# A change to a kernel

A Trainium2 kernel in Tile. Each change is traced through the code before it is run; then its result is given, and at the end why.

## The inputs

From the reference program:

~~~python
kernel_name = 'mk_prb_d2_jaxref_r8_d4d57d'
~~~

The reference program's inputs, by name, type and shape:

~~~text
L0_attn_X: float32 [8, 256, 128]
L0_attn_ln_g: float32 [128]
L0_attn_ln_b: float32 [128]
L0_attn_W_up1: float32 [256, 128]
L0_attn_conv_w: float32 [256, 1, 4]
L0_attn_conv_b: float32 [256]
L0_attn_W_ll: float32 [288, 256]
L0_attn_b_ll: float32 [288]
L0_attn_A_log: float32 [256, 16]
L0_attn_W_up2: float32 [256, 128]
L0_attn_W_down: float32 [128, 256]
L0_attn_b_down: float32 [128]
L0_ffn_Wr: float32 [128, 8]
L0_ffn_W1: float32 [8, 128, 512]
L0_ffn_b1: float32 [8, 512]
L0_ffn_W2: float32 [8, 512, 128]
L0_ffn_b2: float32 [8, 128]
L1_attn_Wq: float32 [8, 16, 16]
L1_attn_Wk: float32 [8, 16, 16]
L1_attn_Wv: float32 [8, 16, 16]
L1_attn_W1: float32 [128, 128]
L1_attn_W2: float32 [128, 128]
L1_attn_gn_w: float32 [128]
L1_attn_gn_b: float32 [128]
L1_ffn_Wr: float32 [128, 16]
L1_ffn_br: float32 [16]
L1_ffn_W1: float32 [16, 128, 512]
L1_ffn_b1: float32 [16, 512]
L1_ffn_W2: float32 [16, 512, 128]
L1_ffn_b2: float32 [16, 128]
~~~

## The kernel

This version passes the check below. Parts that the changes do not touch are left out, as marked.

~~~python
from contextlib import ExitStack
import concourse.bass as bass
import concourse.tile as tile
from concourse import mybir
from concourse.masks import make_identity
from concourse._compat import with_exitstack
F32 = mybir.dt.float32
I32 = mybir.dt.int32
BF16 = mybir.dt.bfloat16
AF = mybir.ActivationFunctionType
ALU = mybir.AluOpType
AX = mybir.AxisListType
PSUM = bass.MemoryType.PSUM
P = 128
NB = 8
L = 256
NT = NB * L
NC = NT // P
DM = 128
D = 256
ND = D // P
N = 16
K = 4
E0 = 8
CAP = 512
NS = CAP // P
DI = 512
NH = DI // P
E1 = 16
HEADS = 8
HD = DM // HEADS
EPS = 1e-5
BLK = 512
NBLK = NT // BLK
NG = 4
EXP_LN = 6
PADL = L + K - 1
SB = 3
BK = 64
T1 = 2 * NT // P + E1 - 1
ROW1 = DM + 2
WB = DI + NH * DM + NH
@with_exitstack
def block_kernel(ctx: ExitStack, tc: tile.TileContext, a: dict, out: bass.AP):
    nc = tc.nc
    def bc(ap, axis, n):
        shape = list(ap.shape)
        shape.insert(axis, n)
        return ap.unsqueeze(axis).to_broadcast(shape)
    const = ctx.enter_context(tc.tile_pool(name="const", bufs=1))
    dram = ctx.enter_context(tc.tile_pool(name="dram", bufs=1, space=bass.MemoryType.DRAM))
    xn_d = dram.tile([NT, DM + E0], F32, name="xn_d")
    acc_d = dram.tile([NT, DM], F32, name="acc_d")
    xs_d = dram.tile([T1 * P, ROW1], F32, name="xs_d")
    C_d = dram.tile([NB, N * L], F32, name="C_d")
    y_d = dram.tile([2 * NT + T1 * P, DM], F32, name="y_d")
    ident = const.tile([P, P], F32, name="ident")
    make_identity(nc, ident)
    ones = const.tile([P, P], F32, name="ones")
    nc.gpsimd.memset(ones, 1.0)
    triu = const.tile([P, P], F32, name="triu")
# ... lines 62 to 65 left out
    eye = const.tile([P, BK], F32, name="eye")
# ... lines 67 to 69 left out
    ones_b = const.tile([P, P], BF16, name="ones_b")
    nc.vector.tensor_copy(ones_b, ones)
    triu_b = const.tile([P, P], BF16, name="triu_b")
    nc.vector.tensor_copy(triu_b, triu)
    eps_t = const.tile([P, 1], F32, name="eps_t")
    nc.gpsimd.memset(eps_t, EPS)
    iota_i = const.tile([P, P], I32, name="iota_i")
    nc.gpsimd.iota(iota_i, pattern=[[1, P]], base=0, channel_multiplier=0)
    iota_f = const.tile([P, P], F32, name="iota_f")
    nc.vector.tensor_copy(iota_f, iota_i)
    tok_i = const.tile([P, 2, NC], I32, name="tok_i")
    nc.gpsimd.iota(tok_i[:, 0, :], pattern=[[0, NC]], base=0, channel_multiplier=NC)
    nc.gpsimd.iota(tok_i[:, 1, :], pattern=[[1, NC]], base=0, channel_multiplier=0)
    tok_f = const.tile([P, 2, NC], F32, name="tok_f")
    nc.vector.tensor_copy(tok_f, tok_i)
    runs = const.tile([P, E0, NC], F32, name="runs")
    nc.gpsimd.memset(runs, 1.0)
    nc.gpsimd.memset(runs[:, :, 0:1], 0.0)
    runs1 = const.tile([P, E1, NC], F32, name="runs1")
    nc.gpsimd.memset(runs1, 1.0)
    nc.gpsimd.memset(runs1[:, :, 0:1], 0.0)
    zrow = const.tile([P, DM + 1], F32, name="zrow")
    nc.gpsimd.memset(zrow, 0.0)
    free_i = const.tile([P, T1], I32, name="free_i")
# ... lines 94 to 96 left out
    rev_i = const.tile([P, E1], I32, name="rev_i")
    nc.gpsimd.iota(rev_i, pattern=[[-1, E1]], base=E1, channel_multiplier=0)
    rev_f = const.tile([P, E1], F32, name="rev_f")
    nc.vector.tensor_copy(rev_f, rev_i)
    def load(name, shape, src=None, pool=const):
        t = pool.tile(shape, F32, name=name + "_sb")
        tf = t.rearrange("p a b -> p (a b)") if src is not None and len(src.shape) < len(shape) else t
        nc.sync.dma_start(tf, a[name] if src is None else src)
        return t
    mid = ctx.enter_context(tc.tile_pool(name="mid", bufs=1))
    ypr = mid.tile([P, NC, DM], F32, name="ypr")
    def order(i, j):
        tc.add_manual_dep(
            i.ins, j.ins.name,
            mybir.DependencyInfo(mybir.DependencyClass.NoSync, mybir.DependencyReason.DATA),
            reason="order",
        )
    def after_all(i, *groups):
        for g in groups:
            for j in g:
                tc.add_manual_dep(
                    i.ins, j.ins.name,
                    mybir.DependencyInfo(mybir.DependencyClass.Sync, mybir.DependencyReason.DATA),
                    reason="rows by index",
                )
    with ExitStack() as l0:
        ET = mybir.EngineType
        l0.enter_context(tc.manual_schedule(engines={ET.PE, ET.Activation, ET.DVE, ET.Pool}))
        main = l0.enter_context(tc.tile_pool(name="main", bufs=1))
        ps_u = l0.enter_context(tc.tile_pool(name="ps_u", bufs=2, space=PSUM))
        ps_y = l0.enter_context(tc.tile_pool(name="ps_y", bufs=1, space=PSUM))
        ps_m = l0.enter_context(tc.tile_pool(name="ps_m", bufs=3, space=PSUM))
        def bank(name, shape):
            return ps_m.tile(shape, F32, name=name, tag="m")
        def exp_and_ln():
            nc.scalar.add_instruction(
                mybir.InstLoadActFuncSet(
                    name=nc.get_next_instruction_name(), act_func_set_id=EXP_LN, ins=[], outs=[]
                )
            )
        dg = main.tile([P, ND, N, P], F32, name="dg")
        sc = main.tile([P, E0, NC], F32, name="sc")
        XnT = main.tile([P, NB, PADL], F32, name="XnT")
        wcv = main.tile([P, K, D], F32, name="wcv")
        An = main.tile([P, ND, N], F32, name="An")
        rA = main.tile([P, ND, N], F32, name="rA")
        def load0(*args):
            return load(*args, pool=main)
        x = main.tile([P, NC, DM], F32, name="x", tag="c8")
        xv = a["x"].rearrange("(c p) d -> p c d", p=P)
# ... lines 147 to 150 left out
        conv_w = main.tile([P, K, D], F32, name="conv_w", tag="Cb", bufs=3)
# ... lines 152 to 158 left out
        conv_b = load0("conv_b", [P, ND])
        NK = (1 << SB) - 1
        bits = main.tile([P, 30 // SB, NK], I32, name="bits")
# ... lines 162 to 164 left out
        )
        wup2 = load0("wup2", [P, D])
        wll = load0("wll", [P, ND, D + 2 * N], a["wll"].rearrange("(c p) e -> p c e", p=P))
        bll_d = load0("bll_d", [P, ND])
        bll_bc = load0("bll_bc", [2 * N, 1])
        bdown = load0("bdown", [P, DM], a["bdown"].partition_broadcast(P))
        b1_0 = load0("b1_0", [P, E0, NH])
        wdown = load0("wdown", [P, ND, DM], a["wdown"].rearrange("(c p) e -> p c e", p=P))
        b2x = load0("b2x", [P, BLK])
        iota_c = main.tile([P, P, NC], BF16, name="iota_c")
        st = main.tile([P, NC, 6], F32, name="st")
        mv = main.tile([P, NC, 2], F32, name="mv")
        sd = main.tile([P, NC], F32, name="sd")
# ... lines 178 to 181 left out
        for c in range(NC):
            if c == 8:
                nc.vector.tensor_scalar(An, An, -1.0, None, ALU.mult)
                nc.vector.reciprocal(rA, An)
            nc.vector.bn_stats(st[:, c, :], x[:, c, :])
            nc.vector.bn_aggr(mv[:, c, :], st[:, c, :])
        nc.scalar.activation(sd, mv[:, :, 1], AF.Sqrt, bias=eps_t)
        for dc in range(ND):
            for n in range(0, N, 4):
                nc.gpsimd.tensor_tensor(
                    dg[:, dc, n : n + 4], bc(ident, 1, 4), bc(rA[:, dc, n : n + 4], 2, P), ALU.mult
                )
        nc.gpsimd.tensor_tensor(wcv, bc(wup1, 1, K), conv_w, ALU.mult)
        rs = main.tile([P, NC], F32, name="rs")
        nc.vector.reciprocal(rs, sd)
        vi = main.tile([P, NC], F32, name="vi")
        nc.vector.tensor_mul(vi, mv[:, :, 1], rs)
        nc.vector.tensor_mul(vi, vi, rs)
        nc.scalar.activation(vi, vi, AF.Sqrt, bias=eps_t)
        nm = main.tile([P, NC], F32, name="nm")
        nc.vector.scalar_tensor_tensor(nm, mv[:, :, 0], -1.0, rs, ALU.mult, ALU.mult)
        xn = main.tile([P, NC, DM], F32, name="xn", tag="d8")
        xh = main.tile([P, NC, DM], F32, name="xh", tag="a8")
        def normalize(c):
            nc.vector.tensor_scalar(
                xn[:, c, :], x[:, c, :], mv[:, c, 0:1], rs[:, c : c + 1], ALU.subtract, ALU.mult
            )
        normalize(0)
        nc.vector.reciprocal(vi, vi)
        rv = main.tile([P, NC], F32, name="rv")
        nc.vector.tensor_mul(rv, rs, vi)
        nc.vector.tensor_mul(nm, nm, vi)
        xnT = main.tile([P, NT], F32, name="xnT", tag="b8")
        pts = {}
        def transposes(h, lo, src, nm_):
            if lo == 0:
                pts[h, nm_] = ps_u.tile([P, 8, P], F32, name=f"pt_{nm_}{h}", tag="u")
            for j in range(lo, lo + 4):
                nc.tensor.transpose(pts[h, nm_][:, j, :], src[:, 8 * h + j, :], ident)
# ... lines 221 to 241 left out
        xn_dv = xn_d.rearrange("(p c) d -> p c d", p=P)
        nc.sync.dma_start(xn_dv[:, :, 0:DM], xn)
        xm = {}
        gate, delta, xT, BT = {}, {}, {}, {}
        def front(q):
            cols = slice(q * BLK, (q + 1) * BLK)
            win = slice(2 * q, 2 * q + 2)
            xq = main.tile([P, ND, BLK], F32, name=f"xm{q}", tag="xm")
            gq = main.tile([P, ND, BLK], F32, name=f"gate{q}", tag="gate", bufs=2)
            xm[q], gate[q] = xq, gq
            for dc in range(ND):
                pu = bank(f"pu{dc}_{q}", [P, BLK])
                for k in range(K):
                    nc.tensor.matmul(
                        pu, wcv[:, k, dc * P : (dc + 1) * P], XnT[:, win, k : k + L],
                        start=(k == 0), stop=(k == K - 1),
                    )
                    if k == 1:
                        yield
                nc.scalar.activation(
                    xq[:, dc, :], pu, AF.Silu if q == 0 else AF.Identity,
                    bias=conv_b[:, dc : dc + 1],
                )
                yield
            for dc in range(ND):
                pg = bank(f"pg{dc}_{q}", [P, BLK])
                nc.tensor.matmul(
                    pg, wup2[:, dc * P : (dc + 1) * P], XnT[:, win, K - 1 :], start=True, stop=True
                )
                if q == 0:
                    nc.scalar.activation(gq[:, dc, :], pg, AF.Silu)
                else:
                    nc.scalar.copy(gq[:, dc, :], pg)
            yield
            if q:
                for t in (xq, gq):
                    f = t.rearrange("p d l -> p (d l)")
                    nc.scalar.activation(f, f, AF.Silu)
            exp_and_ln()
            dq = main.tile([P, ND, BLK], F32, name=f"delta{q}", tag="delta", bufs=2)
            z = main.tile([P, ND, BLK], F32, name=f"z{q}", tag="z")
            w = main.tile([P, ND, BLK], F32, name=f"w{q}", tag="w")
            delta[q] = dq
            for dc in range(ND):
                pd = bank(f"pd{dc}_{q}", [P, BLK])
                for kc in range(ND):
# ... lines 288 to 301 left out
            BC = main.tile([2 * N, BLK], F32, name=f"BC{q}", tag="BC")
# ... lines 303 to 310 left out
            BTq = main.tile([P, 8, N + 2], F32, name=f"BT{q}", tag="BT", bufs=2)
# ... lines 312 to 322 left out
            for i in range(2):
# ... lines 324 to 331 left out
                xTb = main.tile([P, 2, D], F32, name=f"xT{b}", tag="xT", bufs=3)
                xSb = main.tile([P, 2, D], F32, name=f"xS{b}", tag="xS", bufs=3)
# ... lines 334 to 342 left out
        thr = main.tile([P, E0], I32, name="thr")
        XgT = {}
        idx = main.tile([P, E0, NS], I32, name="idx")
        gs = main.tile([P, E0, NS], F32, name="gs")
        GT = main.tile([P, P], F32, name="GT")
        jl = main.tile([P, E0, NC], BF16, name="jl")
        jh = main.tile([P, E0, NC], F32, name="jh")
        def small(name, dt=F32, **kw):
            return main.tile([P, E0, NC], dt, name=name, **kw)
        def search():
            for i in range(30 // SB):
                cand = main.tile([P, NK, E0], I32, name=f"cand{i}", tag="cand", bufs=2)
# ... lines 355 to 357 left out
                ge = main.tile([P, NK, E0, NC], BF16, name=f"ge{i}", tag="ge")
# ... lines 359 to 361 left out
                cp = main.tile([P, NK, E0], BF16, name=f"cp{i}", tag="cp", bufs=2)
# ... lines 363 to 370 left out
                keep = main.tile([P, NK, E0], I32, name=f"keep{i}", tag="keep", bufs=2)
                nc.vector.tensor_scalar(keep, pc, CAP - 0.5, None, ALU.is_ge)
                m = main.tile([P, E0], I32, name=f"m{i}", tag="m", bufs=2)
# ... lines 374 to 378 left out
            def before(v, inc, tag):
                pp = bank(f"pp_{tag}", [P, E0, NC])
                ppf = pp.rearrange("p e c -> p (e c)")
                nc.tensor.matmul(ppf, triu, v.rearrange("p e c -> p (e c)"), start=True, stop=False)
                nc.tensor.matmul(ppf, ones, inc.rearrange("p e c -> p (e c)"), start=False, stop=True)
                return pp
            def runs_before(v, tag):
                inc = small(f"inc_{tag}", tag="inc")
                nc.vector.tensor_tensor_scan(
                    inc.rearrange("p e c -> p (e c)"), runs.rearrange("p e c -> p (e c)"),
                    v.rearrange("p e c -> p (e c)"), 0.0, ALU.mult, ALU.add,
                )
                nc.vector.tensor_sub(inc, inc, v)
                return inc
# ... lines 393 to 397 left out
            cgt = main.tile([P, E0], F32, name="cgt")
# ... lines 399 to 404 left out
            room = main.tile([P, E0], F32, name="room")
            nc.vector.tensor_scalar(room, pc, -1.0, float(CAP), ALU.mult, ALU.add)
            fit = small("fit", tag="fit")
            nc.vector.tensor_tensor(fit, pe, bc(room, 2, NC), ALU.is_lt)
            nc.vector.tensor_mul(fit, fit, eq)
            nc.vector.tensor_add(gt, gt, fit)
            inc = runs_before(gt, "sel")
            G = main.tile([P, NC, E0], F32, name="G")
            nc.vector.tensor_mul(G.rearrange("p c e -> p e c"), gt, sc)
            slot = small("slot")
            nc.vector.tensor_scalar(slot, gt, -4096.0, 4096.0, ALU.mult, ALU.add)
            yield
            pp = before(gt, inc, "sel")
            pg = bank("pG", [P, P])
            nc.tensor.transpose(pg, G.rearrange("p c e -> p (c e)"), ident)
            nc.scalar.copy(GT, pg)
            yield
            nc.vector.tensor_add(slot, slot, pp)
            slot_i = small("slot_i", I32, tag="fit")
            nc.vector.tensor_copy(slot_i, slot)
            half_i = small("half_i", I32, tag="eq")
            nc.vector.tensor_scalar(half_i, slot_i, 7, None, ALU.logical_shift_right)
# ... lines 427 to 429 left out
        def select(e):
            ol = main.tile([P, P, NC], BF16, name=f"ol{e}", tag="ol")
            nc.vector.tensor_tensor(ol, iota_c, bc(jl[:, e, :], 1, P), ALU.is_equal)
            oh = main.tile([P, NC, NS], F32, name=f"oh{e}", tag="oh")
# ... lines 434 to 436 left out
            rr = main.tile([P, NC, 2, NS], BF16, name=f"rr{e}", tag="rr")
# ... lines 438 to 446 left out
            tk = main.tile([P, NS], F32, name=f"tk{e}", tag="tk", bufs=2)
# ... lines 448 to 450 left out
            xg = main.tile([P, NS, DM + E0], F32, name=f"xg{e}", tag="xg", bufs=2)
# ... lines 452 to 462 left out
            if e % 4 == 0:
                XgT[e // 4] = main.tile(
# ... lines 465 to 470 left out
        def scatter(e, s, oc):
            i = nc.gpsimd.indirect_dma_start(
                out=acc_d,
                out_offset=bass.IndirectOffsetOnAxis(ap=idx[:, e, s : s + 1], axis=0),
                in_=oc, in_offset=None, compute_op=ALU.add,
            )
            if s:
                tc.declare_no_dep(
                    i.ins, group=f"added{e}", reason="an expert's rows are all different"
                )
            after_all(i, acc0, added[4 * (e - 1) : 4 * e] if e else [])
            tc.add_to_no_dep_group(f"added{e}", i.ins)
            added.append(i)
        def experts():
            w12 = {}
            def weights(e):
                w1 = main.tile([P, DI], F32, name=f"w1_{e}", tag="w1", bufs=2)
                nc.sync.dma_start(w1, a["w1_0"][e])
                w2 = main.tile([P, NH, DM], F32, name=f"w2_{e}", tag="w2", bufs=2)
                nc.sync.dma_start(w2, a["w2_0"][e].rearrange("(c p) m -> p c m", p=P))
                w12[e] = w1, w2
            weights(0)
            late = None
            for e in range(E0):
                if e + 1 < E0:
                    weights(e + 1)
                w1, w2 = w12[e]
                ht = main.tile([P, NH, CAP], F32, name=f"ht{e}", tag=("c8", "d8")[e % 2])
                ph = {}
                for hc in range(NH):
                    ph[hc] = bank(f"ph{e}_{hc}", [P, CAP])
                    nc.tensor.matmul(
                        ph[hc], w1[:, hc * P : (hc + 1) * P], XgT[e // 4][:, e % 4, :],
                        start=True, stop=True,
                    )
                    if hc == 1:
                        if late is not None:
                            scatter(*late)
                            late = None
                        yield
                    if hc > 1:
                        for j in (hc - 2,) if hc == 2 else (1, 2, 3):
                            nc.scalar.activation(
                                ht[:, j, :], ph[j], AF.Gelu, bias=b1_0[:, e, j : j + 1]
                            )
                exp_and_ln()
                yield
                for s in range(NS):
                    po = bank(f"po{e}_{s}", [P, DM])
                    for hc in range(NH):
                        nc.tensor.matmul(
                            po, ht[:, hc, s * P : (s + 1) * P], w2[:, hc, :],
                            start=(hc == 0), stop=(hc == NH - 1),
                        )
                    oc = main.tile([P, DM], F32, name=f"oc{e}_{s}", tag="oc", bufs=4)
                    nc.scalar.activation(oc, po, AF.Copy, scale=gs[:, e, s : s + 1])
                    if late is not None:
                        scatter(*late)
                    late = e, s, oc
                    yield
            scatter(*late)
            yield
        units = [(b, g, dc) for b in range(NB) for g in range(N // NG) for dc in range(ND)]
        PER = len(units) // NB
        Bd, Cb, pys, U, ab, hh = {}, {}, {}, {}, {}, {}
        def spread_c(b, g):
            t = main.tile([P, NG, L], F32, name=f"Cb{b}_{g}", tag="Cb", bufs=3)
            nc.sync.dma_start(
                t.rearrange("p n l -> p (n l)"),
                C_d[b, g * NG * L : (g + 1) * NG * L].partition_broadcast(P),
            )
            Cb[b, g] = t
        def spread_b(b, g):
            t = main.tile([P, 4, 2, BK], F32, name=f"Bd{b}_{g}", tag="Bd", bufs=2)
            j = 4 * (b % 2)
            for i in range(2):
                w = slice(2 * i, 2 * i + 2)
                nc.gpsimd.tensor_tensor(
                    t[:, w], eye.unsqueeze(1).unsqueeze(1).to_broadcast([P, 2, 2, BK]),
                    bc(BT[b // 2][:, j + 2 * i : j + 2 * i + 2, NG * g + 2 : NG * g + 4], 3, BK),
                    ALU.mult,
                )
            Bd[b, g] = t
        def x_times_b(k):
            b, g, dc = units[k]
            U[k] = ps_u.tile([P, NG, L], F32, name=f"u{k}", tag="u")
            for c in range(2):
                for half in range(2):
                    for r in range(2):
                        rows = slice(r * BK, (r + 1) * BK)
                        t0 = c * P + half * BK
                        nc.tensor.matmul(
                            U[k][:, 2 * r : 2 * r + 2, t0 : t0 + BK],
                            xT[b][r ^ half][rows, c, dc * P : (dc + 1) * P],
                            Bd[b, g][rows, 2 * c + half], start=True, stop=True,
                        )
        def decays(k):
            b, g, dc = units[k]
            ab[k] = main.tile([P, NG, L], F32, name=f"ab{k}", tag="ab", bufs=3)
            for n in range(NG):
                nc.scalar.activation(
                    ab[k][:, n, :], delta[b // 2][:, dc, (b % 2) * L : (b % 2 + 1) * L], AF.Exp,
                    scale=An[:, dc, g * NG + n : g * NG + n + 1],
                )
        def steps(k):
            hh[k] = main.tile([P, NG, L], F32, name=f"h{k}", tag="h", bufs=4)
            nc.vector.scalar_tensor_tensor(U[k], ab[k], -1.0, U[k], ALU.add, ALU.mult)
            nc.vector.memset(ab[k][:, :, 0:1], 0.0)
            hf, af, uf = (t.rearrange("p n l -> p (n l)") for t in (hh[k], ab[k], U[k]))
            return nc.vector.tensor_tensor_scan(hf, af, uf, 0.0, ALU.mult, ALU.add)
        def times_c(k, w):
            b, g, dc = units[k]
            nc.gpsimd.tensor_mul(hh[k][:, w], hh[k][:, w], Cb[b, g][:, w])
        def sums(k):
            b, g, dc = units[k]
            if g == 0 and dc == 0:
                pys[b] = ps_y.tile([P, ND, L], F32, name=f"py{b}", tag="y")
            for n in range(NG):
                nc.tensor.matmul(
                    pys[b][:, dc, :], dg[:, dc, g * NG + n, :], hh[k][:, n, :],
                    start=(g == 0 and dc == 0 and n == 0),
                    stop=(k % PER == PER - 1 and n == NG - 1),
                )
        def gated(b):
            t = gate[b // 2][:, :, (b % 2) * L : (b % 2 + 1) * L]
            nc.vector.tensor_mul(t, pys[b], t)
        def down(b):
            po = bank(f"pyo{b}", [P, 2, DM])
            for c in range(2):
                for d in range(ND):
                    t0 = (b % 2) * L + c * P
                    nc.tensor.matmul(
                        po[:, c, :], gate[b // 2][:, d, t0 : t0 + P], wdown[:, d, :],
                        start=(d == 0), stop=False,
                    )
                rows = slice(32 * (b // 2), 32 * (b // 2) + 32)
                cc = 2 * (b % 2) + c
                nc.tensor.matmul(
                    po[:, c, :], GT[rows, :], b2x[rows, cc * DM : (cc + 1) * DM],
                    start=False, stop=True,
                )
            nc.scalar.copy(ypr[:, 2 * b : 2 * b + 2, :], po)
        pl = bank("pl", [P, NC, E0])
        for c in range(NC):
            nc.tensor.matmul(
                pl[:, c, :], xnT[:, c * P : (c + 1) * P], wr0, start=True, stop=True
            )
        mx = main.tile([P, NC], F32, name="mx")
        nc.vector.tensor_reduce(mx, pl, AX.X, ALU.max)
        ex = main.tile([P, NC, E0], F32, name="ex")
# ... lines 621 to 623 left out
        sm = main.tile([P, NC], F32, name="sm")
# ... lines 625 to 633 left out
        for i, _ in enumerate(front(0)):
# ... lines 635 to 639 left out
        for _ in range(2):
# ... lines 641 to 643 left out
        def base():
            for h in range(4):
                t = x[:, 4 * h : 4 * h + 4, :]
                nc.gpsimd.tensor_add(t, t, xn[:, 4 * h : 4 * h + 4, :])
                yield
                nc.gpsimd.tensor_add(t, t, bc(bdown, 1, 4))
                yield
            acc0.append(nc.sync.dma_start(acc_d.rearrange("(p c) d -> p c d", p=P), x))
        acc0 = []
        running = [find, base()]
        START = {0: [front, 1], 15: [front, 2], 31: [front, 3]}
        SEL0 = None
        LATE = 40
        chosen = 0
        work = experts()
        for k in range(len(units) + 4):
            if k in START:
                f, q = START[k]
                running.insert(0, f(q))
            if k < len(units):
                b, g, dc = units[k]
                scanned = steps(k)
            if 1 <= k <= len(units):
                if k < LATE:
                    times_c(k - 1, slice(0, NG))
                else:
                    times_c(k - 1, slice(0, NG // 2))
                    next(work, None)
                    times_c(k - 1, slice(NG // 2, NG))
            if k + 1 < len(units):
                x_times_b(k + 1)
            if 2 <= k < len(units) + 2:
                sums(k - 2)
            if k + 2 < len(units):
                decays(k + 2)
                if dc == 0 and k + 2 < len(units):
                    spread_c(*units[k + 2][0:2])
                    spread_b(*units[k + 2][0:2])
            if k >= PER + 1 and (k - 1) % PER == 0:
                gated((k - 1) // PER - 1)
            if k >= PER + 3 and (k - 3) % PER == 0:
                down((k - 3) // PER - 1)
            for t in list(running):
                if next(t, 0) == 0:
                    running.remove(t)
                    if t is find:
                        SEL0 = k + 1
            if SEL0 is not None and k >= SEL0 and (k - SEL0) % 3 == 0 and chosen < E0:
                t = select(chosen)
                next(t)
                running.append(t)
                chosen += 1
            if 0 in XgT:
                next(work, None)
            if k == 20:
                i = nc.sync.dma_start(xs_v[:, :, 0 : DM + 1], bc(zrow, 1, T1))
                after_all(i, [scanned])
                unused.append(i)
# ... lines 702 to 706 left out
        for _ in work:
# ... lines 708 to 712 left out
    l1.enter_context(tc.manual_schedule(engines={ET.PE, ET.Activation, ET.DVE}))
    main = l1.enter_context(tc.tile_pool(name="main1", bufs=1))
    work = l1.enter_context(tc.tile_pool(name="work1", bufs=2))
    ps_a = l1.enter_context(tc.tile_pool(name="ps_a", bufs=6, space=PSUM))
    ps_r = l1.enter_context(tc.tile_pool(name="ps_r", bufs=2, space=PSUM))
    def bank1(name, shape):
        return ps_a.tile(shape, F32, name=name, tag="a")
    x1 = main.tile([P, NC, DM], F32, name="x1")
# ... lines 721 to 736 left out
    vz = [main.tile([P, 4, HEADS, 2 * HD], F32, name=f"vz{i}") for i in range(2)]
    for t in vz:
        nc.gpsimd.memset(t, 0.0)
    xk = main.tile([P, NC, 2, ROW1], F32, name="xk")
# ... lines 741 to 746 left out
    st = main.tile([P, NC, 6], F32, name="st1")
    mv = main.tile([P, NC, 2], F32, name="mv1")
    sd = main.tile([P, NC], F32, name="sd1")
    rs = main.tile([P, NC], F32, name="rs1")
    xnT = main.tile([P, NT], F32, name="xn1T")
    pw = bank1("pw", [P, P])
    nc.tensor.matmul(pw, wvT, cen, start=True, stop=True)
    wv = const.tile([P, P], F32, name="wv")
# ... lines 755 to 757 left out
    def deviation(q):
        qs = quarter[q]
        nc.vector.tensor_add(x1[:, qs, :], x1[:, qs, :], ypr[:, qs, :])
        for c in range(4 * q, 4 * q + 4):
            nc.vector.bn_stats(st[:, c, :], x1[:, c, :])
        for c in range(4 * q, 4 * q + 4):
            nc.vector.bn_aggr(mv[:, c, :], st[:, c, :])
        nc.scalar.activation(sd[:, qs], mv[:, qs, 1], AF.Sqrt, bias=eps_t)
    def normal(q):
        qs = quarter[q]
        nc.vector.reciprocal(rs[:, qs], sd[:, qs])
        pt = bank1(f"pt1_{q}", [P, BLK])
        for c in range(4 * q, 4 * q + 4):
            nc.vector.tensor_scalar(
                xn[:, c, :], x1[:, c, :], mv[:, c, 0:1], rs[:, c : c + 1],
                ALU.subtract, ALU.mult,
            )
        for j in range(4):
            nc.tensor.transpose(pt[:, j * P : (j + 1) * P], xn[:, 4 * q + j, :], ident)
        nc.scalar.copy(xnT[:, q * BLK : (q + 1) * BLK], pt)
    def logits(q):
        for c in range(4 * q, 4 * q + 4):
            nc.tensor.matmul(
                pl[:, c, :], xnT[:, c * P : (c + 1) * P], wr1, start=True, stop=True
            )
# ... lines 783 to 790 left out
    decay = main.tile([P, HEADS, 3 * P], F32, name="decay_sb")
# ... lines 792 to 794 left out
    def project_qk(q, g):
        for nm, w in (("q", wq[g]), ("k", wk[g])):
            t = main.tile([P, BLK], F32, name=f"{nm}T{g}_{q}", tag=f"{nm}T{g}", bufs=2)
            pq = bank1(f"p{nm}{g}_{q}", [P, BLK])
            nc.tensor.matmul(pq, w, xnT[:, q * BLK : (q + 1) * BLK], start=True, stop=True)
            nc.scalar.copy(t, pq)
            qk[q, nm, g] = t
    def project_v(q):
        pv = bank1(f"pv{q}", [P, 4, DM])
        for j in range(4):
            c = 4 * q + j
            nc.tensor.matmul(pv[:, j, :], xnT[:, c * P : (c + 1) * P], wv, start=True, stop=True)
        for g in range(2):
            nc.scalar.copy(
                vz[q % 2].rearrange("p c (i g) e -> p c i g e", g=2)[:, :, :, g, g * HD : (g + 1) * HD],
                pv.rearrange("p c (i g e) -> p c i g e", g=2, e=HD)[:, :, :, g, :],
            )
    for g in range(2):
        project_qk(0, g)
    pr = main.tile([P, NC, E1], F32, name="pr")
    nc.vector.tensor_add(pr, pl, bc(br1, 1, NC))
    mx = main.tile([P, NC], F32, name="mx1")
# ... lines 817 to 819 left out
    sm = main.tile([P, NC], F32, name="sm1")
# ... lines 821 to 824 left out
    sg = main.tile([P, NT], F32, name="sg")
    for q in range(NBLK):
        pg = bank1(f"pgl{q}", [P, BLK])
# ... lines 828 to 830 left out
    left = main.tile([P, NC, E1], F32, name="left")
    hits = []
    for k in range(2):
# ... lines 834 to 836 left out
        hit = main.tile([P, NC, E1], F32, name=f"hit{k}")
# ... lines 838 to 844 left out
    mark = main.tile([P, E1, NC], F32, name="mark")
# ... lines 846 to 848 left out
    mark_b = main.tile([P, E1, NC], BF16, name="mark_b")
    nc.vector.tensor_copy(mark_b, mark)
    inc = main.tile([P, E1, NC], F32, name="inc1")
# ... lines 852 to 855 left out
    last_b = main.tile([P, E1], BF16, name="last_b")
    nc.vector.tensor_copy(last_b, inc[:, :, NC - 1])
    exc_b = main.tile([P, E1, NC], BF16, name="exc_b")
# ... lines 859 to 861 left out
    pp = bank1("pp1", [P, E1, NC])
# ... lines 863 to 865 left out
    tl_i = main.tile([P, E1], I32, name="tl_i")
    nc.vector.tensor_scalar(tl_i, pn, float(P - 1), None, ALU.add)
    nc.vector.tensor_scalar(tl_i, tl_i, 7, None, ALU.logical_shift_right)
    tl = main.tile([P, E1], F32, name="tl")
    nc.vector.tensor_copy(tl, tl_i)
    end = main.tile([P, E1], F32, name="end")
    nc.vector.tensor_tensor_scan(end, ones[:, 0:E1], tl, 0.0, ALU.mult, ALU.add)
    base = main.tile([P, E1], F32, name="base")
    nc.vector.tensor_sub(base, end, tl)
    place = main.tile([P, E1, NC], F32, name="place")
# ... lines 876 to 879 left out
    for k in range(2):
        nc.vector.tensor_mul(hits[k], hits[k], place.rearrange("p e c -> p c e"))
        t = main.tile([P, NC], I32, name=f"pos{k}")
# ... lines 883 to 885 left out
    tb = main.tile([P, T1, E1], F32, name="tb")
    nc.vector.tensor_tensor(tb, bc(end, 1, T1), bc(iota_f[:, 0:T1], 2, E1), ALU.is_le)
    bank_f = main.tile([P, T1], F32, name="bank_f")
    nc.vector.tensor_reduce(bank_f, tb, AX.X, ALU.add)
    bank_i = main.tile([P, T1], I32, name="bank_i")
# ... lines 891 to 903 left out
    gt1 = main.tile([P, NC, E1], F32, name="gt1")
    nc.vector.tensor_mul(gt1, pr, mark.rearrange("p e c -> p c e"))
    gT = main.tile([E1, NT], F32, name="gT")
    def gate_rows(q):
        pt = bank1(f"pgt{q}", [E1, BLK])
        for j in range(4):
            nc.tensor.transpose(pt[:, j * P : (j + 1) * P], gt1[:, 4 * q + j, :], ident)
        nc.scalar.copy(gT[:, q * BLK : (q + 1) * BLK], pt)
    G = 4
    AHEAD = 14
    xt, ws, xTs, hids = {}, {}, {}, {}
    def rows(g):
        n = min(G, T1 - G * g)
        t = work.tile([P, G, ROW1], F32, name=f"xt{g}", tag="xt", bufs=3)
        after_all(nc.sync.dma_start(t[:, 0:n, :], xs_v[:, G * g : G * g + n, :]), unused, sent)
        xt[g] = t
    def weights(t):
        w = work.tile([P, WB], F32, name=f"wb{t}", tag="wb", bufs=AHEAD)
        b = nc.sync.value_load(bank_i[0:1, t : t + 1], min_val=0, max_val=E1 - 1)
        nc.sync.dma_start(w, a["bank"][bass.ds(b, 1)].rearrange("o p d -> (o p) d"))
        ws[t] = w
    put = []
    def tile_in(t):
        pt = bank1(f"pxt{t}", [P, P])
        nc.tensor.transpose(pt, xt[t // G][:, t % G, 0:DM], ident)
        xTs[t] = work.tile([P, P], F32, name=f"xT{t}", tag="xT", bufs=3)
        nc.vector.tensor_copy(xTs[t], pt)
    def tile_hidden(t):
        w = ws[t]
        ph = bank1(f"ph1_{t}", [P, NH, P])
        for hc in range(NH):
# ... lines 935 to 937 left out
        hids[t] = work.tile([P, NH, P], F32, name=f"hid{t}", tag="hid", bufs=3)
        for hc in range(NH):
# ... lines 940 to 943 left out
    def tile_out(t):
        w, xr = ws[t], xt[t // G][:, t % G, :]
        py = bank1(f"py1_{t}", [P, DM])
        for hc in range(NH):
# ... lines 948 to 951 left out
        yo = work.tile([P, DM], F32, name=f"yo{t}", tag="yo", bufs=4)
# ... lines 953 to 966 left out
    def scores(b, g):
# ... lines 968 to 981 left out
        for i in range(4):
            t = work.tile([P, 3 * P], F32, name=f"st{b}_{g}_{i}", tag="st", bufs=8)
# ... lines 984 to 986 left out
    def values(b, g, sts, pret):
        b0 = (b % 2) * L
        z = vz[(b // 2) % 2]
        for part in range(2):
            for i in range(4):
                cols = slice(part * 2 * P, (part + 2) * P if part == 0 else 3 * P)
                nc.tensor.matmul(
                    pret[32 * i : 32 * i + 32, b0 + part * P : b0 + L],
                    z[:, 2 * (b % 2) + part, 2 * i + g, :], sts[i][:, cols],
                    start=(g == 0 and part == 0), stop=(g == 1 and part == 1),
                )
    def norm(q, pret):
        cols = slice(q * BLK, (q + 1) * BLK)
        sq = work.tile([P, BLK], F32, name=f"sq{q}", tag="sq", bufs=1)
        nc.scalar.activation(sq, pret, AF.Square)
        rt = work.tile([P, BLK], F32, name=f"rt{q}", tag="rt", bufs=1)
# ... lines 1003 to 1006 left out
        nc.scalar.activation(sq, pvar, AF.Sqrt, bias=eps_t)
# ... lines 1008 to 1024 left out
    waiting = None
    post = None
    pret = None
    for i in range(2 * NB):
        b, g = divmod(i, 2)
        q, j = divmod(i, 4)
        if j == 0:
            pret = ps_r.tile([P, BLK], F32, name=f"pret{q}", tag="r")
# ... lines 1033 to 1047 left out
        waiting = new
# ... lines 1049 to 1069 left out
    for q in range(4):
        y = work.tile([P, WB], F32, name=f"y{q}", tag="wb", bufs=AHEAD)
# ... lines 1072 to 1074 left out
        xq = x1[:, quarter[q], :]
# ... lines 1076 to 1078 left out
def _decay():
    import numpy as np
    lin = np.linspace(np.log(1.0 / 512.0), np.log(1.0 / 32.0), HEADS)
    gammas = (1.0 - np.exp(lin)).astype(np.float32).astype(np.float64)
    diff = np.arange(L)[None, :] - np.arange(P)[:, None]
    d = np.where(
        diff[None] >= 0, gammas[:, None, None] ** np.maximum(diff, 0)[None], 0.0
    ).astype(np.float32)
    return np.ascontiguousarray(np.concatenate([d, d[:, :, :P]], axis=2).transpose(1, 0, 2))
def _columns(v, *lead):
    import numpy as np
    v = np.asarray(v)
    v = v.reshape(*v.shape[:-1], -1, P)
    return np.ascontiguousarray(np.moveaxis(v, -1, 0))
def _heads(w, spread):
    import numpy as np
    w = np.asarray(w)
    bd = np.zeros((P, P), w.dtype)
    for h in range(HEADS):
        if spread is None:
            bd[h * HD : (h + 1) * HD, h * HD : (h + 1) * HD] = w[h]
        elif h % 2 == spread:
            c = 32 * (h // 2)
            bd[h * HD : (h + 1) * HD, c : c + HD] = w[h]
    return bd
def _blocks(v):
    import numpy as np
    v = np.asarray(v)
    t = np.zeros((4, 4, E0, 4, DM), v.dtype)
    for c in range(4):
        t[:, c, :, c, :] = v
    return t.reshape(P, 4 * DM)
def _mean():
    import numpy as np
    return np.kron(np.eye(HEADS), np.full((HD, HD), 1.0 / HD)).astype(np.float32)
def _banks(w1, b1, w2):
    import numpy as np
    w1, b1, w2 = np.asarray(w1), np.asarray(b1), np.asarray(w2)
    w2 = w2.reshape(E1, NH, P, DM).transpose(0, 2, 1, 3).reshape(E1, P, NH * DM)
    return np.ascontiguousarray(
        np.concatenate([w1, w2, b1.reshape(E1, NH, P).transpose(0, 2, 1)], axis=2)
    )
# ... lines 1121 to 1165 left out
def kernel(**inputs):
# ... lines 1167 to 1170 left out
    for name, v in _layout(inputs).items():
        arrays[f"in_{name}_dram"] = v
        args[name] = nc.dram_tensor(
            f"in_{name}_dram", v.shape, mybir.dt.from_np(v.dtype), kind="ExternalInput"
        ).ap()
    out = nc.dram_tensor("out_0_dram", (NT, DM), F32, kind="ExternalOutput").ap()
# ... lines 1177 to 1181 left out
~~~

## The check

Each version is built for the chip and then run in the instruction-level simulator with its race detector on. The run must end, and the outputs must be finite and agree with the reference within bounds. A version can fail by a data race, a semaphore race, a deadlock, NaN or inf, wrong values, a read of memory that it has not written, or a refusal by the build. The simulator fills memory that was never written with NaN and refuses most reads of bytes that still belong to an earlier tile. Tile gives a tile its slot at its first write; tiles of one tag take their slots in the order in which the code first writes them, while other ready work may be reordered; a deadlock over slots is found when the kernel is built.

## Change 1, to the kernel above

~~~diff
--- before.py
+++ after.py
@@ -125,7 +125,7 @@
         main = l0.enter_context(tc.tile_pool(name="main", bufs=1))
         ps_u = l0.enter_context(tc.tile_pool(name="ps_u", bufs=2, space=PSUM))
         ps_y = l0.enter_context(tc.tile_pool(name="ps_y", bufs=1, space=PSUM))
-        ps_m = l0.enter_context(tc.tile_pool(name="ps_m", bufs=3, space=PSUM))
+        ps_m = l0.enter_context(tc.tile_pool(name="ps_m", bufs=2, space=PSUM))
         def bank(name, shape):
             return ps_m.tile(shape, F32, name=name, tag="m")
         def exp_and_ln():
@@ -134,7 +134,7 @@
                     name=nc.get_next_instruction_name(), act_func_set_id=EXP_LN, ins=[], outs=[]
                 )
             )
-        dg = main.tile([P, ND, N, P], F32, name="dg")
+        dg = main.tile([P, ND, N, BK], F32, name="dg")
         sc = main.tile([P, E0, NC], F32, name="sc")
         XnT = main.tile([P, NB, PADL], F32, name="XnT")
         wcv = main.tile([P, K, D], F32, name="wcv")
@@ -169,8 +169,13 @@
         bll_bc = load0("bll_bc", [2 * N, 1])
         bdown = load0("bdown", [P, DM], a["bdown"].partition_broadcast(P))
         b1_0 = load0("b1_0", [P, E0, NH])
-        wdown = load0("wdown", [P, ND, DM], a["wdown"].rearrange("(c p) e -> p c e", p=P))
-        b2x = load0("b2x", [P, BLK])
+        wdown = main.tile([P, ND, 2, DM], F32, name="wdown_sb")
+        for j in range(2):
+            nc.sync.dma_start(
+                wdown[j * BK : (j + 1) * BK],
+                a["wdown"].rearrange("(c i p) e -> p c i e", p=BK, i=2),
+            )
+        b2x = load0("b2x", [P, NB, DM])
         iota_c = main.tile([P, P, NC], BF16, name="iota_c")
         st = main.tile([P, NC, 6], F32, name="st")
         mv = main.tile([P, NC, 2], F32, name="mv")
@@ -187,9 +192,9 @@
             nc.vector.bn_aggr(mv[:, c, :], st[:, c, :])
         nc.scalar.activation(sd, mv[:, :, 1], AF.Sqrt, bias=eps_t)
         for dc in range(ND):
-            for n in range(0, N, 4):
+            for n in range(0, N, 8):
                 nc.gpsimd.tensor_tensor(
-                    dg[:, dc, n : n + 4], bc(ident, 1, 4), bc(rA[:, dc, n : n + 4], 2, P), ALU.mult
+                    dg[:, dc, n : n + 8], bc(eye, 1, 8), bc(rA[:, dc, n : n + 8], 2, BK), ALU.mult
                 )
         nc.gpsimd.tensor_tensor(wcv, bc(wup1, 1, K), conv_w, ALU.mult)
         rs = main.tile([P, NC], F32, name="rs")
@@ -247,7 +252,7 @@
             cols = slice(q * BLK, (q + 1) * BLK)
             win = slice(2 * q, 2 * q + 2)
             xq = main.tile([P, ND, BLK], F32, name=f"xm{q}", tag="xm")
-            gq = main.tile([P, ND, BLK], F32, name=f"gate{q}", tag="gate", bufs=2)
+            gq = main.tile([P, 2, ND, 2, P], F32, name=f"gate{q}", tag="gate", bufs=2)
             xm[q], gate[q] = xq, gq
             for dc in range(ND):
                 pu = bank(f"pu{dc}_{q}", [P, BLK])
@@ -263,19 +268,25 @@
                     bias=conv_b[:, dc : dc + 1],
                 )
                 yield
-            for dc in range(ND):
-                pg = bank(f"pg{dc}_{q}", [P, BLK])
-                nc.tensor.matmul(
-                    pg, wup2[:, dc * P : (dc + 1) * P], XnT[:, win, K - 1 :], start=True, stop=True
-                )
+            for i in range(2):
+                pg = bank(f"pg{i}_{q}", [P, ND, 2, P])
+                for dc in range(ND):
+                    for j in range(2):
+                        nc.tensor.matmul(
+                            pg[j * BK : (j + 1) * BK, dc],
+                            wup2[:, dc * P + i * BK : dc * P + (i + 1) * BK],
+                            XnT[:, win, K - 1 + j * P : K - 1 + (j + 1) * P],
+                            start=True, stop=True,
+                        )
                 if q == 0:
-                    nc.scalar.activation(gq[:, dc, :], pg, AF.Silu)
+                    nc.scalar.activation(gq[:, i], pg, AF.Silu)
                 else:
-                    nc.scalar.copy(gq[:, dc, :], pg)
+                    nc.scalar.copy(gq[:, i], pg)
             yield
             if q:
-                for t in (xq, gq):
-                    f = t.rearrange("p d l -> p (d l)")
+                for f in (
+                    xq.rearrange("p d l -> p (d l)"), gq.rearrange("p i d b l -> p (i d b l)")
+                ):
                     nc.scalar.activation(f, f, AF.Silu)
             exp_and_ln()
             dq = main.tile([P, ND, BLK], F32, name=f"delta{q}", tag="delta", bufs=2)
@@ -409,14 +420,17 @@
             nc.vector.tensor_mul(fit, fit, eq)
             nc.vector.tensor_add(gt, gt, fit)
             inc = runs_before(gt, "sel")
-            G = main.tile([P, NC, E0], F32, name="G")
-            nc.vector.tensor_mul(G.rearrange("p c e -> p e c"), gt, sc)
+            G = main.tile([P, 2, NB, E0], F32, name="G")
+            nc.vector.tensor_mul(
+                G.rearrange("p j b e -> p e b j"), gt.rearrange("p e (b j) -> p e b j", j=2),
+                sc.rearrange("p e (b j) -> p e b j", j=2),
+            )
             slot = small("slot")
             nc.vector.tensor_scalar(slot, gt, -4096.0, 4096.0, ALU.mult, ALU.add)
             yield
             pp = before(gt, inc, "sel")
             pg = bank("pG", [P, P])
-            nc.tensor.transpose(pg, G.rearrange("p c e -> p (c e)"), ident)
+            nc.tensor.transpose(pg, G.rearrange("p j b e -> p (j b e)"), ident)
             nc.scalar.copy(GT, pg)
             yield
             nc.vector.tensor_add(slot, slot, pp)
@@ -581,35 +595,36 @@
         def times_c(k, w):
             b, g, dc = units[k]
             nc.gpsimd.tensor_mul(hh[k][:, w], hh[k][:, w], Cb[b, g][:, w])
+        py = ps_y.tile([P, 2, 2, ND, P], F32, name="py")
         def sums(k):
             b, g, dc = units[k]
-            if g == 0 and dc == 0:
-                pys[b] = ps_y.tile([P, ND, L], F32, name=f"py{b}", tag="y")
             for n in range(NG):
-                nc.tensor.matmul(
-                    pys[b][:, dc, :], dg[:, dc, g * NG + n, :], hh[k][:, n, :],
-                    start=(g == 0 and dc == 0 and n == 0),
-                    stop=(k % PER == PER - 1 and n == NG - 1),
-                )
+                for i, j in ((0, 0), (1, 1), (0, 1), (1, 0)):
+                    rows, cols = slice(i * BK, (i + 1) * BK), slice(j * BK, (j + 1) * BK)
+                    nc.tensor.matmul(
+                        py[cols, i, b % 2, dc, :], dg[rows, dc, g * NG + n, :],
+                        hh[k][rows, n, j * P : (j + 1) * P],
+                        start=(g == 0 and dc == 0 and n == 0),
+                        stop=(k % PER == PER - 1 and n == NG - 1),
+                    )
         def gated(b):
-            t = gate[b // 2][:, :, (b % 2) * L : (b % 2 + 1) * L]
-            nc.vector.tensor_mul(t, pys[b], t)
+            t = gate[b // 2][:, :, :, b % 2, :]
+            nc.vector.tensor_mul(t, py[:, :, b % 2], t)
         def down(b):
-            po = bank(f"pyo{b}", [P, 2, DM])
-            for c in range(2):
-                for d in range(ND):
-                    t0 = (b % 2) * L + c * P
-                    nc.tensor.matmul(
-                        po[:, c, :], gate[b // 2][:, d, t0 : t0 + P], wdown[:, d, :],
-                        start=(d == 0), stop=False,
-                    )
-                rows = slice(32 * (b // 2), 32 * (b // 2) + 32)
-                cc = 2 * (b % 2) + c
-                nc.tensor.matmul(
-                    po[:, c, :], GT[rows, :], b2x[rows, cc * DM : (cc + 1) * DM],
-                    start=False, stop=True,
-                )
-            nc.scalar.copy(ypr[:, 2 * b : 2 * b + 2, :], po)
+            po = [bank(f"pyo{b}_{j}", [P, DM]) for j in range(2)]
+            for d in range(ND):
+                for i in range(2):
+                    for j in range(2):
+                        rows = slice(j * BK, (j + 1) * BK)
+                        nc.tensor.matmul(
+                            po[j], gate[b // 2][rows, i, d, b % 2, :], wdown[rows, d, i, :],
+                            start=(d == 0 and i == 0), stop=False,
+                        )
+            for j in range(2):
+                rows = slice(j * BK, (j + 1) * BK)
+                nc.tensor.matmul(po[j], GT[rows, :], b2x[rows, b, :], start=False, stop=True)
+            for j in range(2):
+                nc.scalar.copy(ypr[:, 2 * b + j, :], po[j])
         pl = bank("pl", [P, NC, E0])
         for c in range(NC):
             nc.tensor.matmul(
@@ -1104,10 +1119,10 @@
 def _blocks(v):
     import numpy as np
     v = np.asarray(v)
-    t = np.zeros((4, 4, E0, 4, DM), v.dtype)
-    for c in range(4):
-        t[:, c, :, c, :] = v
-    return t.reshape(P, 4 * DM)
+    t = np.zeros((2, NB, E0, NB, DM), v.dtype)
+    for b in range(NB):
+        t[:, b, :, b, :] = v
+    return t.reshape(P, NB, DM)
 def _mean():
     import numpy as np
     return np.kron(np.eye(HEADS), np.full((HD, HD), 1.0 / HD)).astype(np.float32)
~~~

### Trace

1. The hunks, in order.
- `ps_m` goes from 3 to 2 slots; every `bank(...)` tile uses tag "m".
- `dg` becomes `[P, ND, N, BK]`, built from `eye` in groups of 8.
- `wdown` becomes `[P, ND, 2, DM]`, loaded by two DMAs. `b2x` becomes `[P, NB, DM]`.
- `gate` becomes `[P, 2, ND, 2, P]`, filled from `pg{i}` by column-tiled matmuls; its Silu flattens the new axes.
- `G` becomes `[P, 2, NB, E0]`, so `GT` rows run (j b e).
- `py` is one PSUM tile `[P, 2, 2, ND, P]` replacing `pys[b]`; `sums`, `gated` and `down` follow it, and `down` takes two banks.
- `_blocks` emits `(P, NB, DM)`.

2. PSUM space. A `ps_u` tile is 8*128*4 = 4096 B, two banks, with 2 slots: 4 banks. `py` is 2*2*2*128*4 = 4096 B: 2 banks. `ps_m` has 2. The total is 8, the limit in the Trainium skill's PSUM page, so the third `ps_m` slot was given up for `py`. In SBUF `dg` loses 8 KiB, `wdown` gains 1 and `b2x` gains 2, so space shrinks.

3. Do the flags in `sums` still accumulate correctly? `py[cols, i, b % 2, dc, :]` puts `i` in bank i, since one `i` is 2*2*128*4 = 2048 B. At g=0, dc=0, n=0 each of the four (i, j) pairs issues `start=True`. By the PSUM page this clears the bits of bank i on the two quadrants of `cols`. At dc=1, n=0 the bits are clear, so that write overwrites. The start for block b+1 also clears bits of block b's half, but not its data, and block b's matmuls are already issued, PE matmuls completing in order. Row half i always goes to bank i, so two row tiles never share a bank here.

4. Does `gated(b)` collide with `sums` of the next block in the same banks? At k=9 `sums(7)` ends b=0, then `gated(0)` reads; at k=10 `sums(8)` writes the other half. Same-tile, same-bank accesses of two engines are ordered by Tile, as the old single `pys` slot also ordered them. The shapes agree: `py[:, :, b % 2]` and `gate[...][:, :, :, b % 2, :]` are both `[P, 2, ND, P]`, with one PSUM input.

5. Values. `py[j*64+c, i, b%2, dc, t]` is channel dc*128+i*64+c at time j*128+t. `pg[j*64.., dc]` uses columns dc*128+i*64 and times K-1+j*128, so `gate` has the same layout; the last index, 3+256 = 259, equals PADL. `wdown` row (c i p) matches. `down` contracts 64 rows j into `po[j]`, chunk 2b+j, which is `ypr[:, 2*b+j]`. `GT` row j*64+b*8+e meets `b2x[rows, b]`, non-zero only for block b. `_blocks` gives 2*8*8 = 128 rows. `eye` is written on left-out lines; its use in `spread_b` with both 64-row halves fits a stacked identity. No fault here.

6. Who holds "m" slots across a yield? In `experts`, `ph[0]` and `ph[1]` are written, then `if hc == 1: ... yield`. The first Gelu, on `ph[0]`, is emitted only after the matmul of `ph[2]`, in the next step. So both slots are held over that yield. Within the expert alone, `ph[2]` waits for Gelu 0 on the Scalar engine, which needs only `ph[0]`: no cycle by itself. `front` also holds one slot over a yield (`if k == 1: yield`, with `pu` half accumulated). `search` holds `pp` over a yield, and `pG` is written while `pp` is live.

7. What runs during the expert's yield? `down(b)` at k = 11, 19, 27, 35, 43, 51, 59, 67. If it falls there, `po[0]` needs a slot; the free one comes from Gelu 0. The copies `nc.scalar.copy(ypr[:, 2 * b + j, :], po[j])` are emitted before Gelu 0 on the Scalar engine, whose order `manual_schedule` is given. The copy waits for `po[0]`, `po[0]` for Gelu 0, and Gelu 0 stands behind the copy. That is a cycle. With three slots the one-bank `down` had exactly the third.

8. When does that happen? Let s be the k at which `0 in XgT` first holds; `find` and `select` are partly left out, so s is not known. An expert takes 6 yields, and the holding yield is step n ≡ 0 mod 6. Before k=40 step n ends iteration s+n. From 40 on, the mid step of k is n = 40-s+2(k-40).
- k=43: n = 46-s, holding for s ≡ 4 mod 6.
- k=51: n = 62-s, holding for s ≡ 2.
- k=27 and k=35 (previous end step): s ≡ 2 and s ≡ 4 again, when s is early enough.

9. Do odd s escape? `front(3)` is inserted at k=31. Its `pu0` is half done at the end of k=31 and `pu1` at the end of k=33. The work step comes after it in the iteration. If that step is the holding one (s ≡ 1 for k=31, s ≡ 3 for k=33, with s no later), `pu` holds one slot and `ph[0]` takes the other. The `ph[1]` matmul then waits on PE. The rest of `pu` is behind it on PE; Gelu 0 is behind the `pu` activation on the Scalar engine. That is a cycle too, where three slots held exactly `pu`, `ph[0]`, `ph[1]`.

10. Does `front` meet `down`? `front(2)` at k=15 has its halves open after 15 and 17 and is closed after 18, so `down` at 19 finds no `pu`. `front(3)` is closed after 34, before 35. These close. `search` with `pp`, `pG` and an open `pu` needs three slots, but its alignment with `front(1)` is left out.

11. Could reordering avoid it? Gelu 0 is ready early, but PE and Activation are both listed in `manual_schedule`, which points to code order on them. Tag "m" tiles also take slots in code order. If the builder could hoist Gelu 0, step 9 would dissolve; the printed code does not show that.

12. Weighing. The arithmetic, flags, layouts and total bank count close. The weak point is the third "m" slot, which `experts`, `front` and `down` use to its limit and which is removed while `down` grows to two banks. For four residues of s mod 6 a cycle appears within reach; s ≡ 0 or 5 may escape these two cases. The forecast is a slot deadlock found at the build, with a pass possible only for a lucky alignment.

Verdict before the run: it deadlocks (chance of passing: 25 in 100).

### Result

The version deadlocked.

~~~text
DeadlockException: Deadlock detected!
Tile w1_3_2104 (needed by I-2105, InstDMACopy from kernel.py::502) is waiting for a slot of tag 'w1' of pool 'main' (bufs=2); all of that tag's slots are held by w1_1_1253, w1_2_1639.
Tile w2_3_2106 (needed by I-2107, InstDMACopy from kernel.py::504) is waiting for a slot of tag 'w2' of pool 'main' (bufs=2); all of that tag's slots are held by w2_1_1255, w2_2_1641.
Tile Cb3_0_1978 (needed by I-1979, InstDMACopy from kernel.py::552) is waiting for a slot of tag 'Cb' of pool 'main' (bufs=3); all of that tag's slots are held by Cb2_1_1548, Cb2_2_1686, Cb2_3_1839.
Tile ph1_1_1646 (needed by I-1647, InstMatmult from kernel.py::516) is waiting for a slot of tag 'm' of pool 'ps_m' (bufs=2); all of that tag's slots are held by ph1_0_1644, pu1_2_1622.
If the tiles on a line above must be live at the same time, raise bufs= for their tag or give some of them another tag.
  line 1192, in kernel: with tile.TileContext(nc) as tc:
~~~

## Trying a fix

Step 9 found this cycle, dated to `front(3)`; the message's `pu1_2` belongs to `front(2)`, at k=17. It and `ph1_0` hold both slots of "m" before `ph1_1`. A repair must stop `front` and `experts` keeping banks across yields, which also removes step 7's cycle.

~~~diff
--- before.py
+++ after.py
@@ -256,4 +256,5 @@
             xm[q], gate[q] = xq, gq
             for dc in range(ND):
+                yield
                 pu = bank(f"pu{dc}_{q}", [P, BLK])
                 for k in range(K):
@@ -262,6 +263,4 @@
                         start=(k == 0), stop=(k == K - 1),
                     )
-                    if k == 1:
-                        yield
                 nc.scalar.activation(
                     xq[:, dc, :], pu, AF.Silu if q == 0 else AF.Identity,
@@ -512,4 +511,8 @@
                 ht = main.tile([P, NH, CAP], F32, name=f"ht{e}", tag=("c8", "d8")[e % 2])
                 ph = {}
+                if late is not None:
+                    scatter(*late)
+                    late = None
+                yield
                 for hc in range(NH):
                     ph[hc] = bank(f"ph{e}_{hc}", [P, CAP])
@@ -518,9 +521,4 @@
                         start=True, stop=True,
                     )
-                    if hc == 1:
-                        if late is not None:
-                            scatter(*late)
-                            late = None
-                        yield
                     if hc > 1:
                         for j in (hc - 2,) if hc == 2 else (1, 2, 3):
~~~

Each generator keeps its number of yields, but `pu` and all four `ph` banks are now written and read within one step. `ph[2]` waits only for Gelu 0, with no foreign Scalar work between. `down` then finds no `pu` or `ph` left open. Space is unchanged. The left-out bodies of `select` and `search` may still hold banks across a yield and meet the two banks of `down`; that is the main risk. Chance of passing: 74 in 100.

The patched version passed the check.

The run confirms that the patched version builds and passes; it was not run on a chip. The patch cures the fault for the check and gives up the split of the `pu` and `ph` work. "A repair must stop `front` and `experts`" is too strong: with `experts` alone mended, an open `pu` leaves one slot, and Gelu 0 can free it for `ph[1]`. The two hunks were not tested apart. Of `search`, the printed lines already show a bank kept across a yield, `pp`, and the patch leaves it so; the passing run shows only that it closes no cycle at these alignments.

## Why change 1 failed

A tile that needs a slot waits until one is released, and on an engine in `manual_schedule` nothing written after it in the region steps past the instruction that waits; the first part is in the message, the second comes from the code. Before the change the third slot of `ps_m` protected the same lines, since an open `pu`, `ph[0]` and `ph[1]` fitted together.

On a chip. The build stops while the instructions are being ordered, so no program exists and nothing reaches a chip.

The trace in hindsight. The forecast of a deadlock was right, and step 9 decided it, though it ties the cycle only to `front(3)`.

Step 10 has the open halves of `front(2)` "after 15 and 17" but tests them only against `down`. Expert 1's hold is step 6, so a stall at k=17 gives s = 11, which is 5 mod 6.

Step 12's "s ≡ 0 or 5 may escape these two cases" does not hold for 0: `down` at k=19 meets a hold at the end of k=18, so s = 6, 12 or 18 is caught. Step 8 left k=19 out.

The value of s rested on left-out lines. The `down` cycle of step 7 needs an even s, so it does not arise at s = 11 and no run showed it. The patched version lacks it, since no `ph` stays open over a yield.

To carry over. When a change lowers `bufs` of a tag shared by interleaved generators under a manual schedule, list every tile held open at each yield, and count the slots for each generator that may be emitted there, at every start it has. A shortage alone is no fault: the four `ph` banks of the patched version pass with two slots. It deadlocks where the read that would free a slot is ordered behind the write that waits for one, on its own engine or through another.
